# A change to a kernel

A Trainium2 kernel in Tile for eight cores. Each change is traced through the code before it is run; then its result is given, and at the end why.

## The inputs

From the reference program:

~~~python
kernel_name = 'mk_seq_preln_d1_jaxref_r8_c4ad2c'
~~~

The reference program's inputs, by name, type and shape, before any split over the cores:

~~~text
L0_attn_x: bfloat16 [8, 512, 128]
L0_attn_Wq: bfloat16 [128, 16, 64]
L0_attn_bq: bfloat16 [16, 64]
L0_attn_Wk: bfloat16 [128, 16, 64]
L0_attn_bk: bfloat16 [16, 64]
L0_attn_Wv: bfloat16 [128, 16, 64]
L0_attn_bv: bfloat16 [16, 64]
L0_attn_Wo: bfloat16 [16, 64, 128]
L0_attn_bo: bfloat16 [128]
L0_attn_gamma: bfloat16 [128]
L0_attn_beta: bfloat16 [128]
L0_ffn_router_w: bfloat16 [64, 128]
L0_ffn_e_bias: bfloat16 [64]
L0_ffn_Wg: bfloat16 [64, 128, 64]
L0_ffn_Wu: bfloat16 [64, 128, 64]
L0_ffn_Wd: bfloat16 [64, 64, 128]
L0_ffn_SWg: bfloat16 [128, 128]
L0_ffn_SWu: bfloat16 [128, 128]
L0_ffn_SWd: bfloat16 [128, 128]
~~~

## The kernel

This version passes the check below. Lines that stand in the diff are not repeated here, as marked.

~~~python
import concourse.bass as bass
import concourse.tile as tile
from concourse import mybir
# ... lines 4 to 12 stand in the diff
    nc = tc.nc
    out = outs[0]
# ... lines 15 to 298 stand in the diff
~~~

## The check

Each version is built for the chip and then run in the instruction-level simulator with its race detector on. The run must end, and the outputs must be finite and agree with the reference within bounds. A version can fail by a data race, a semaphore race, a deadlock, NaN or inf, wrong values, a read of memory that it has not written, or a refusal by the build. The simulator fills memory that was never written with NaN and refuses most reads of bytes that still belong to an earlier tile. Tile gives a tile its slot at its first write; tiles of one tag take their slots in the order in which the code first writes them, while other ready work may be reordered; a deadlock over slots is found when the kernel is built.

## Change 1, to the kernel above

~~~diff
--- before.py
+++ after.py
@@ -4,9 +4,11 @@
 BF = mybir.dt.bfloat16
 F32 = mybir.dt.float32
 FH = mybir.dt.float16
+I32 = mybir.dt.int32
 ALU = mybir.AluOpType
 AF = mybir.ActivationFunctionType
 AX = mybir.AxisListType
+ET = mybir.EngineType
 def input_shard_spec():
     return {"L0_attn_x": (("core_a", "core_b", "hbm"), None, None)}
 def kernel(tc, ins, outs):
@@ -15,284 +17,411 @@
     I = {k[3:]: v for k, v in ins.items()}
     with tc.tile_pool(name="const", bufs=1) as const, tc.tile_pool(name="work", bufs=1) as work, \
             tc.tile_pool(name="rot", bufs=2) as rot:
-        xt = const.tile([128, 4, 128], BF, name="xt")
-        nc.sync.dma_start(out=xt[:], in_=I["attn_x"].rearrange("b (p t) d -> p (b t) d", t=4))
-        wq = const.tile([128, 1024], BF, name="wq")
-        nc.scalar.dma_start(out=wq[:], in_=I["attn_Wq"].rearrange("d h k -> d (h k)"))
-        wk = const.tile([128, 1024], BF, name="wk")
-        nc.sync.dma_start(out=wk[:], in_=I["attn_Wk"].rearrange("d h k -> d (h k)"))
-        bstk = const.tile([24, 128], BF, name="bstk")
-        for n, nm in enumerate(("attn_bq", "attn_bk", "attn_bv")):
-            nc.scalar.dma_start(out=bstk[8 * n:8 * n + 8, :], in_=I[nm].rearrange("(c h) k -> c (h k)", h=2))
-        wv = const.tile([128, 1024], BF, name="wv")
-        nc.sync.dma_start(out=wv[:], in_=I["attn_Wv"].rearrange("d h k -> d (h k)"))
-        wo = const.tile([128, 8, 128], BF, name="wo")
-        nc.sync.dma_start(out=wo[:], in_=I["attn_Wo"].rearrange("(c h) k d -> (h k) c d", h=2))
-        rwn = const.tile([64, 128], BF, name="rwn")
-        nc.sync.dma_start(out=rwn[:], in_=I["ffn_router_w"][:, :])
-        bc = {}
-        for nm, n in (("attn_bo", 128), ("attn_gamma", 128), ("attn_beta", 128), ("ffn_e_bias", 64)):
-            t = const.tile([128, n], BF, name="bc_" + nm)
-            nc.sync.dma_start(out=t[:], in_=I[nm][:].partition_broadcast(128))
-            bc[nm] = t
-        sg = const.tile([128, 128], BF, name="sg")
-        nc.sync.dma_start(out=sg[:], in_=I["ffn_SWg"][:, :])
-        su = const.tile([128, 128], BF, name="su")
-        nc.sync.dma_start(out=su[:], in_=I["ffn_SWu"][:, :])
-        sd = const.tile([128, 128], BF, name="sd")
-        nc.sync.dma_start(out=sd[:], in_=I["ffn_SWd"][:, :])
-        wg = const.tile([128, 64, 64], BF, name="wg")
-        wu = const.tile([128, 64, 64], BF, name="wu")
-        wd = const.tile([128, 32, 128], BF, name="wd")
-        for q in range(4):
-            e = slice(16 * q, 16 * q + 16)
-            nc.sync.dma_start(out=wg[:, e, :], in_=I["ffn_Wg"][e].rearrange("e h i -> h e i"))
-            nc.sync.dma_start(out=wu[:, e, :], in_=I["ffn_Wu"][e].rearrange("e h i -> h e i"))
-            nc.sync.dma_start(out=wd[:, 8 * q:8 * q + 8, :], in_=I["ffn_Wd"][e].rearrange("(c e) i h -> (e i) c h", e=2))
-        ident = const.tile([128, 128], BF, name="ident")
-        nc.gpsimd.memset(ident[:], 0.0)
-        nc.gpsimd.affine_select(out=ident[:], in_=ident[:], compare_op=ALU.not_equal, fill=1.0, base=0,
-                                pattern=[[-1, 128]], channel_multiplier=1)
-        identh = const.tile([128, 128], FH, name="identh")
-        nc.gpsimd.tensor_copy(out=identh[:], in_=ident[:])
-        identf = const.tile([128, 128], F32, name="identf")
-        nc.gpsimd.tensor_copy(out=identf[:], in_=ident[:])
-        epst = const.tile([128, 2], F32, name="epst")
-        nc.vector.memset(epst[:, 0:1], 1e-5)
-        nc.vector.memset(epst[:, 1:2], 1e-3)
-        V = const.tile([128, 4, 16, 65], FH, name="V")
-        nc.gpsimd.memset(V[:, :, :, 64:65], 1.0)
-        def layernorm_stats(src, eps, nm):
-            st = work.tile([128, 4, 6], F32, name="st_" + nm)
-            mv = work.tile([128, 4, 2], F32, name="mv_" + nm)
-            rs = work.tile([128, 4], F32, name="rs_" + nm)
-            for t in range(4):
-                nc.vector.bn_stats(out=st[:, t, :], in_=src[:, t, :])
-            for t in range(4):
-                nc.vector.bn_aggr(out=mv[:, t, :], in_=st[:, t, :])
-            nc.scalar.activation(out=rs[:], in_=mv[:, :, 1], func=AF.Sqrt, bias=epst[:, 0:1] if eps == 1e-5 else epst[:, 1:2])
-            nc.vector.reciprocal(out=rs[:], in_=rs[:])
-            return mv, rs
-        mv, rs = layernorm_stats(xt, 1e-5, "x")
-        h = const.tile([128, 4, 128], FH, name="h")
-        for t in range(4):
-            nc.vector.tensor_scalar(out=h[:, t, :], in0=xt[:, t, :], scalar1=mv[:, t, 0:1], scalar2=rs[:, t:t + 1],
-                                    op0=ALU.subtract, op1=ALU.mult)
-        hb = const.tile([128, 4, 128], F32, name="hb")
-        for t in range(4):
-            nc.gpsimd.tensor_scalar(out=hb[:, t, :], in0=xt[:, t, :], scalar1=mv[:, t, 0:1], scalar2=rs[:, t:t + 1],
-                                    op0=ALU.subtract, op1=ALU.mult)
-        nc.gpsimd.tensor_tensor(out=hb[:], in0=hb[:], in1=bc["attn_bo"][:].unsqueeze(1).to_broadcast([128, 4, 128]), op=ALU.add)
-        xb = const.tile([128, 4, 128], F32, name="xb")
-        nc.gpsimd.tensor_tensor(out=xb[:], in0=xt[:], in1=bc["attn_beta"][:].unsqueeze(1).to_broadcast([128, 4, 128]), op=ALU.add)
-        hT = const.tile([128, 512], FH, name="hT")
-        bT = const.tile([128, 24], F32, name="bT")
-        rwT = const.tile([128, 64], BF, name="rwT")
-        ctx = const.tile([128, 4, 16, 64], FH, name="ctx")
-        ctxT = const.tile([128, 8, 512], FH, name="ctxT")
-        rden = const.tile([128, 16, 4], F32, name="rden")
-        with tc.psum_pool(name="ps_s", bufs=3) as ps_s, tc.psum_pool(name="ps_o", bufs=2) as ps_o:
-            p = ps_o.tile([128, 512], FH, tag="o")
-            for t in range(4):
-                nc.tensor.transpose(p[:, 128 * t:128 * t + 128], h[:, t, :], identh[:])
-            nc.vector.tensor_copy(out=hT[:], in_=p[:])
-            p = ps_o.tile([128, 512], BF, tag="o")
-            nc.tensor.transpose(p[:, 0:24], bstk[:], ident[0:24, 0:24])
-            nc.vector.tensor_copy(out=bT[:], in_=p[:, 0:24])
-            nc.tensor.transpose(p[:, 64:128], rwn[:], ident[0:64, 0:64])
-            nc.vector.tensor_copy(out=rwT[:], in_=p[:, 64:128])
-            def qk(j):
-                ps = ps_s.tile([128, 2, 512], F32, tag="s")
-                Q = rot.tile([128, 512], FH, tag="Q")
-                K = rot.tile([128, 512], FH, tag="K")
-                nc.tensor.matmul(ps[:, 0, :], lhsT=wq[:, 128 * j:128 * j + 128], rhs=hT[:], start=True, stop=True)
-                nc.tensor.matmul(ps[:, 1, :], lhsT=wk[:, 128 * j:128 * j + 128], rhs=hT[:], start=True, stop=True)
-                nc.vector.tensor_scalar(out=Q[:], in0=ps[:, 0, :], scalar1=bT[:, j:j + 1], scalar2=None, op0=ALU.add)
-                if j == 0:
-                    nc.scalar.activation(out=K[:], in_=ps[:, 1, :], func=AF.Identity, bias=bT[:, 8 + j:9 + j])
-                else:
-                    nc.vector.tensor_scalar(out=K[:], in0=ps[:, 1, :], scalar1=bT[:, 8 + j:9 + j], scalar2=None, op0=ALU.add)
-                return Q, K
-            def scores(j, Q, K):
-                P = rot.tile([128, 4, 2, 512], BF, tag="P")
+        fin = const.tile([128, 4, 128], BF, name="fin")
+        with tc.manual_schedule(engines={ET.PE, ET.Activation, ET.DVE, ET.Pool}):
+            body(tc, nc, I, const, work, rot, fin)
+        every = const.tile([128, 8, 512], BF, name="every")
+        with tc.collective(replica_groups=[list(range(8))], shared_outs=[every[:]], sems=1) as cc:
+            (recv,) = cc.sems
+            inc = cc.remote_dma_broadcast_einops(every[:], fin[:].rearrange("p t d -> p (t d)"), remote_sem=recv,
+                                                 repeat="R p f -> S p R f")
+            cc.wait_inc(recv, inc, acquire=[every[:]])
+        nc.sync.dma_start(out=out.rearrange("r (p t) d -> p r (t d)", t=4), in_=every[:])
+def body(tc, nc, I, const, work, rot, fin):
+    V_, S_, P_, T_ = nc.vector, nc.scalar, nc.gpsimd, nc.tensor
+    def load(name, shape, src, eng=nc.sync):
+        t = const.tile(shape, BF, name=name)
+        eng.dma_start(out=t[:], in_=src)
+        return t
+    xt = load("xt", [128, 4, 128], I["attn_x"].rearrange("b (p t) d -> p (b t) d", t=4))
+    wk = load("wk", [128, 1024], I["attn_Wk"].rearrange("d h k -> d (h k)"))
+    wq = load("wq", [128, 1024], I["attn_Wq"].rearrange("d h k -> d (h k)"))
+    bstk = const.tile([24, 128], BF, name="bstk")
+    for n, nm in enumerate(("attn_bq", "attn_bk", "attn_bv")):
+        nc.sync.dma_start(out=bstk[8 * n:8 * n + 8, :], in_=I[nm].rearrange("(c h) k -> c (h k)", h=2))
+    wv = load("wv", [128, 1024], I["attn_Wv"].rearrange("d h k -> d (h k)"))
+    bc = {}
+    for nm, n in (("attn_bo", 128), ("attn_beta", 128), ("attn_gamma", 128), ("ffn_e_bias", 64)):
+        bc[nm] = load("bc_" + nm, [128, n], I[nm][:].partition_broadcast(128))
+    wo = load("wo", [128, 8, 128], I["attn_Wo"].rearrange("(c h) k d -> (h k) c d", h=2))
+    rwn = load("rwn", [64, 128], I["ffn_router_w"][:, :])
+    sg = load("sg", [128, 128], I["ffn_SWg"][:, :])
+    su = load("su", [128, 128], I["ffn_SWu"][:, :])
+    sd = load("sd", [128, 128], I["ffn_SWd"][:, :])
+    wg = const.tile([128, 64, 64], BF, name="wg")
+    wu = const.tile([128, 64, 64], BF, name="wu")
+    wd = const.tile([128, 32, 128], BF, name="wd")
+    for q in range(4):
+        e = slice(16 * q, 16 * q + 16)
+        nc.sync.dma_start(out=wg[:, e, :], in_=I["ffn_Wg"][e].rearrange("e h i -> h e i"))
+        nc.sync.dma_start(out=wu[:, e, :], in_=I["ffn_Wu"][e].rearrange("e h i -> h e i"))
+        nc.sync.dma_start(out=wd[:, 8 * q:8 * q + 8, :], in_=I["ffn_Wd"][e].rearrange("(c e) i h -> (e i) c h", e=2))
+    epst = const.tile([128, 2], F32, name="epst")
+    V_.memset(epst[:, 0:1], 1e-5)
+    V_.memset(epst[:, 1:2], 1e-3)
+    zero = const.tile([128, 512], BF, name="zero")
+    V_.memset(zero[:], 0.0)
+    pre = const.tile([128, 2], F32, name="pre")
+    S_.activation(out=pre[:], in_=epst[:], func=AF.Ln)
+    S_.activation(out=pre[:], in_=pre[:], func=AF.Exp)
+    ident = const.tile([128, 128], BF, name="ident")
+    P_.memset(ident[:], 0.0)
+    P_.affine_select(out=ident[:], in_=ident[:], compare_op=ALU.not_equal, fill=1.0, base=0,
+                     pattern=[[-1, 128]], channel_multiplier=1)
+    identh = const.tile([128, 128], FH, name="identh")
+    P_.tensor_copy(out=identh[:], in_=ident[:])
+    V = [[const.tile([128, 8, 65], FH, name=f"V{s}{n}") for n in range(2)] for s in range(4)]
+    for s in range(4):
+        for n in range(2):
+            P_.memset(V[s][n][:, :, 64:65], 1.0)
+    identf = const.tile([128, 128], F32, name="identf")
+    P_.tensor_copy(out=identf[:], in_=ident[:])
+    def stats(src, nt, nm):
+        st = work.tile([128, nt, 6], F32, name="st_" + nm)
+        mv = work.tile([128, nt, 2], F32, name="mv_" + nm)
+        for t in range(nt):
+            V_.bn_stats(out=st[:, t, :], in_=src[:, t, :])
+        for t in range(nt):
+            V_.bn_aggr(out=mv[:, t, :], in_=st[:, t, :])
+        return mv
+    def rsqrt_act(mv, nt, ei, nm):
+        rs = work.tile([128, nt], F32, name="rs_" + nm)
+        S_.activation(out=rs[:], in_=mv[:, :, 1], func=AF.Ln, bias=epst[:, ei:ei + 1])
+        S_.activation(out=rs[:], in_=rs[:], func=AF.Exp, scale=-0.5)
+        return rs
+    def rsqrt_newton(mv, nt, eps, nm):
+        v = work.tile([128, nt], F32, name="nv_" + nm)
+        a = work.tile([128, nt], F32, name="na_" + nm)
+        rs = work.tile([128, nt], F32, name="rs_" + nm)
+        V_.tensor_scalar(out=v[:], in0=mv[:, :, 1], scalar1=eps, scalar2=None, op0=ALU.add)
+        V_.tensor_scalar(out=a[:].bitcast(I32), in0=v[:].bitcast(I32), scalar1=1, scalar2=None, op0=ALU.logical_shift_right)
+        V_.tensor_scalar(out=rs[:].bitcast(I32), in0=a[:].bitcast(I32), scalar1=-1, scalar2=0x5f3759df, op0=ALU.mult, op1=ALU.add)
+        for _ in range(3):
+            V_.scalar_tensor_tensor(out=a[:], in0=rs[:], scalar=-0.5, in1=rs[:], op0=ALU.mult, op1=ALU.mult)
+            V_.tensor_tensor(out=a[:], in0=a[:], in1=v[:], op=ALU.mult)
+            V_.scalar_tensor_tensor(out=rs[:], in0=a[:], scalar=1.5, in1=rs[:], op0=ALU.add, op1=ALU.mult)
+        return rs
+    ps_x_cm = tc.psum_pool(name="ps_x", bufs=1)
+    ps_x = ps_x_cm.__enter__()
+    ps_a_cm = tc.psum_pool(name="ps_a", bufs=2)
+    ps_a = ps_a_cm.__enter__()
+    warm = ps_a.tile([128, 2, 512], F32, tag="s")
+    for _ in range(11):
+        T_.matmul(warm[:, 0, :], lhsT=zero[:, 0:128], rhs=zero[:], start=True, stop=True)
+    mv0 = stats(xt, 4, "x")
+    rs0 = rsqrt_act(mv0, 4, 0, "x")
+    h = const.tile([128, 4, 128], FH, name="h")
+    hT = const.tile([128, 512], FH, name="hT")
+    ph = ps_x.tile([128, 512], FH, tag="t")
+    for t in range(4):
+        V_.tensor_scalar(out=h[:, t, :], in0=xt[:, t, :], scalar1=mv0[:, t, 0:1], scalar2=rs0[:, t:t + 1],
+                         op0=ALU.subtract, op1=ALU.mult)
+        T_.transpose(ph[:, 128 * t:128 * t + 128], h[:, t, :], identh[:])
+    bT = const.tile([128, 24], F32, name="bT")
+    V_.tensor_copy(out=hT[:, 0:256], in_=ph[:, 0:256])
+    V_.tensor_copy(out=hT[:, 256:512], in_=ph[:, 256:512])
+    pb = ps_x.tile([128, 512], BF, tag="o")
+    T_.transpose(pb[:, 0:24], bstk[:], ident[0:24, 0:24])
+    V_.tensor_copy(out=bT[:], in_=pb[:, 0:24])
+    rwT = const.tile([128, 64], BF, name="rwT")
+    hb = const.tile([128, 4, 128], F32, name="hb")
+    for t in range(4):
+        P_.tensor_scalar(out=hb[:, t, :], in0=xt[:, t, :], scalar1=mv0[:, t, 0:1], scalar2=rs0[:, t:t + 1],
+                         op0=ALU.subtract, op1=ALU.mult)
+    P_.tensor_tensor(out=hb[:], in0=hb[:], in1=bc["attn_bo"][:].unsqueeze(1).to_broadcast([128, 4, 128]), op=ALU.add)
+    xb = const.tile([128, 4, 128], F32, name="xb")
+    P_.tensor_tensor(out=xb[:], in0=xt[:], in1=bc["attn_beta"][:].unsqueeze(1).to_broadcast([128, 4, 128]), op=ALU.add)
+    K = [const.tile([128, 512], FH, name=f"K{j}") for j in range(8)]
+    Q = {}
+    P = {}
+    ctx = {}
+    ctxT = [[const.tile([128, 256], FH, name=f"ctxT{u}{j}") for j in range(8)] for u in range(2)]
+    rden = const.tile([128, 16, 4], F32, name="rden")
+    sc = {}
+    def kproj(j, on_act=False):
+        ps = ps_a.tile([128, 512], F32, tag="p", name="pk")
+        T_.matmul(ps[:], lhsT=wk[:, 128 * j:128 * j + 128], rhs=hT[:], start=True, stop=True)
+        if on_act:
+            S_.activation(out=K[j][:], in_=ps[:], func=AF.Identity, bias=bT[:, 8 + j:9 + j])
+        else:
+            V_.tensor_scalar(out=K[j][:], in0=ps[:], scalar1=bT[:, 8 + j:9 + j], scalar2=None, op0=ALU.add)
+    def qproj(u, j):
+        ps = ps_a.tile([128, 512], F32, tag="p", name="pq")
+        T_.matmul(ps[:, 0:256], lhsT=wq[:, 128 * j:128 * j + 128], rhs=hT[:, 256 * u:256 * u + 256], start=True, stop=True)
+        q = rot.tile([128, 256], FH, tag="Q", bufs=4, name="Q")
+        V_.tensor_scalar(out=q[:], in0=ps[:, 0:256], scalar1=bT[:, j:j + 1], scalar2=None, op0=ALU.add)
+        Q[u, j] = q
+    def vproj(s, n, on_act=False):
+        ps = ps_a.tile([128, 512], F32, tag="p", name="pv")
+        T_.matmul(ps[:], lhsT=hT[:, 128 * s:128 * s + 128], rhs=wv[:, 512 * n:512 * n + 512], start=True, stop=True)
+        o, i = V[s][n][:, :, 0:64], ps[:].rearrange("p (h k) -> p h k", k=64)
+        if on_act:
+            S_.copy(out=o, in_=i)
+        else:
+            V_.tensor_copy(out=o, in_=i)
+    def scores(m):
+        u, j, sp = m // 16, (m % 16) // 2, m % 2
+        ps = ps_a.tile([128, 2, 512], F32, tag="s", name="sc")
+        for s in range(2):
+            for a in range(2):
+                T_.matmul(ps[:, a, 256 * s:256 * s + 256],
+                          lhsT=K[j][64 * a:64 * a + 64, 128 * (2 * sp + s):128 * (2 * sp + s) + 128],
+                          rhs=Q[u, j][64 * a:64 * a + 64, :], start=True, stop=True)
+        sc[m] = ps
+    def expo(m):
+        p = rot.tile([128, 2, 2, 256], BF, tag="P", bufs=7, name="P")
+        S_.activation(out=p[:].rearrange("p a s q -> p a (s q)"), in_=sc.pop(m)[:], func=AF.Exp, scale=0.125)
+        P[m] = p
+    def pv(u, j):
+        po = ps_x.tile([128, 2, 2, 65], F32, tag="o", name="po")
+        for a in range(2):
+            for qt in range(2):
                 for s in range(4):
-                    ps = ps_s.tile([128, 2, 512], F32, tag="s")
-                    for a in range(2):
-                        nc.tensor.matmul(ps[:, a, :], lhsT=K[64 * a:64 * a + 64, 128 * s:128 * s + 128],
-                                         rhs=Q[64 * a:64 * a + 64, :], start=True, stop=True)
-                    nc.scalar.activation(out=P[:, s, :, :], in_=ps[:], func=AF.Exp, scale=0.125)
-                return P
-            def vproj(s):
-                ps = ps_s.tile([128, 2, 512], F32, tag="s")
-                for n in range(2):
-                    nc.tensor.matmul(ps[:, n, :], lhsT=hT[:, 128 * s:128 * s + 128], rhs=wv[:, 512 * n:512 * n + 512],
-                                     start=True, stop=True)
-                    nc.vector.tensor_copy(out=V[:, s, 8 * n:8 * n + 8, 0:64],
-                                          in_=ps[:, n, :].rearrange("p (h k) -> p h k", k=64))
-            def pv(j, P):
-                for a in range(2):
-                    hh = 2 * j + a
-                    po = ps_o.tile([128, 4, 65], F32, tag="o")
-                    for qt in range(4):
-                        for s in range(4):
-                            nc.tensor.matmul(po[:, qt, :], lhsT=P[:, s, a, 128 * qt:128 * qt + 128], rhs=V[:, s, hh, :],
-                                             start=(s == 0), stop=(s == 3))
-                    nc.vector.reciprocal(out=rden[:, hh, :], in_=po[:, :, 64])
-                    nc.vector.tensor_tensor(out=ctx[:, :, hh, :], in0=po[:, :, 0:64],
-                                            in1=rden[:, hh, :].unsqueeze(2).to_broadcast([128, 4, 64]), op=ALU.mult)
-                pt = ps_o.tile([128, 512], FH, tag="o")
-                for qt in range(4):
-                    nc.tensor.transpose(pt[:, 128 * qt:128 * qt + 128],
-                                        ctx[:, qt, 2 * j:2 * j + 2, :].rearrange("p h k -> p (h k)"), identh[:])
-                nc.vector.tensor_scalar(out=ctxT[:, j, :], in0=pt[:], scalar1=bT[:, 16 + j:17 + j], scalar2=None, op0=ALU.add)
-            QK = qk(0)
-            P = scores(0, *QK)
-            for s in range(4):
-                vproj(s)
-            QK = qk(1)
-            for j in range(8):
-                if j + 1 < 8:
-                    Pn = scores(j + 1, *QK)
-                if j + 2 < 8:
-                    QK = qk(j + 2)
-                pv(j, P)
-                P = Pn
-        x1 = const.tile([128, 4, 128], F32, name="x1")
-        h2 = const.tile([128, 4, 128], F32, name="h2")
-        h2T = const.tile([128, 512], BF, name="h2T")
-        h2L = const.tile([128, 512], BF, name="h2L")
-        y = work.tile([128, 4, 128], F32, name="y")
-        with tc.psum_pool(name="ps_a", bufs=1) as ps_a:
-            pa = ps_a.tile([128, 4, 128], F32, name="pa")
-            for qt in range(4):
-                for j in range(8):
-                    nc.tensor.matmul(pa[:, qt, :], lhsT=ctxT[:, j, 128 * qt:128 * qt + 128], rhs=wo[:, j, :],
-                                     start=(j == 0), stop=(j == 7))
-            for t in range(4):
-                nc.vector.tensor_tensor(out=y[:, t, :], in0=pa[:, t, :], in1=hb[:, t, :], op=ALU.add)
-            mv, rs = layernorm_stats(y, 1e-3, "y")
-            for t in range(4):
-                nc.vector.scalar_tensor_tensor(out=x1[:, t, :], in0=y[:, t, :], scalar=mv[:, t, 0:1], in1=bc["attn_gamma"][:],
-                                               op0=ALU.subtract, op1=ALU.mult)
-                nc.vector.scalar_tensor_tensor(out=x1[:, t, :], in0=x1[:, t, :], scalar=rs[:, t:t + 1], in1=xb[:, t, :],
-                                               op0=ALU.mult, op1=ALU.add)
-            mv, rs = layernorm_stats(x1, 1e-5, "z")
-            pt = ps_a.tile([128, 512], F32, name="pt")
-            for t in range(4):
-                nc.vector.tensor_scalar(out=h2[:, t, :], in0=x1[:, t, :], scalar1=mv[:, t, 0:1], scalar2=rs[:, t:t + 1],
+                    T_.matmul(po[:, a, qt, :], lhsT=P[16 * u + 2 * j + s // 2][:, a, s % 2, 128 * qt:128 * qt + 128],
+                              rhs=V[s][j // 4][:, (2 * j + a) % 8, :], start=(s == 0), stop=(s == 3))
+        r = rden[:, 8 * u + j, :].rearrange("p (a q) -> p a q", a=2)
+        V_.reciprocal(out=r, in_=po[:, :, :, 64])
+        c = rot.tile([128, 2, 2, 64], FH, tag="ctx", bufs=3, name="ctx")
+        V_.tensor_tensor(out=c[:].rearrange("p t a k -> p a t k"), in0=po[:, :, :, 0:64],
+                         in1=r.unsqueeze(3).to_broadcast([128, 2, 2, 64]), op=ALU.mult)
+        ctx[u, j] = c
+    def trc(u, j):
+        pt = ps_x.tile([128, 256], FH, tag="t", name="pt")
+        for qt in range(2):
+            T_.transpose(pt[:, 128 * qt:128 * qt + 128], ctx[u, j][:, qt, :, :].rearrange("p h k -> p (h k)"), identh[:])
+        V_.tensor_scalar(out=ctxT[u][j][:], in0=pt[:], scalar1=bT[:, 16 + j:17 + j], scalar2=None, op0=ALU.add)
+    pa = {}
+    def womm(u, js):
+        if u not in pa:
+            pa[u] = ps_a.tile([128, 2, 128], F32, tag="p", name="pa")
+        for j in js:
+            for qt in range(2):
+                T_.matmul(pa[u][:, qt, :], lhsT=ctxT[u][j][:, 128 * qt:128 * qt + 128], rhs=wo[:, j, :],
+                          start=(j == 0 and qt == 0), stop=(j == 7), skip_group_check=True)
+    x1 = [const.tile([128, 2, 128], F32, name=f"x1{u}") for u in range(2)]
+    h2T = [const.tile([128, 256], BF, name=f"h2T{u}") for u in range(2)]
+    cb = [const.tile([128, 32, 256], BF, name=f"cb{u}") for u in range(2)]
+    def chain(u):
+        y = work.tile([128, 2, 128], F32, name=f"y{u}")
+        h2 = work.tile([128, 2, 128], F32, name=f"h2{u}")
+        h2L = work.tile([128, 256], BF, name=f"h2L{u}")
+        sig = work.tile([128, 2, 64], F32, name=f"sig{u}")
+        sfc = work.tile([128, 2, 64], F32, name=f"sfc{u}")
+        st = {}
+        TT = V_.tensor_tensor
+        tl = lambda nm, *shape: work.tile([128, *shape], F32, name=f"{nm}{u}")
+        def rsq(mv, ei, nm):
+            return rsqrt_act(mv, 2, ei, nm) if u == 0 else rsqrt_newton(mv, 2, (1e-5, 1e-3)[ei], nm)
+        def c1():
+            TT(out=y[:], in0=pa[u][:], in1=hb[:, 2 * u:2 * u + 2, :], op=ALU.add)
+            st["mv"] = stats(y, 2, f"y{u}")
+        def c2():
+            st["rs"] = rsq(st["mv"], 1, f"y{u}")
+            for t in range(2):
+                V_.scalar_tensor_tensor(out=x1[u][:, t, :], in0=y[:, t, :], scalar=st["mv"][:, t, 0:1], in1=bc["attn_gamma"][:],
                                         op0=ALU.subtract, op1=ALU.mult)
-                nc.tensor.transpose(pt[:, 128 * t:128 * t + 128], h2[:, t, :], identf[:])
-            nc.scalar.copy(out=h2T[:], in_=pt[:])
-            nc.vector.tensor_tensor(out=h2L[:], in0=pt[:], in1=h2T[:], op=ALU.subtract)
-        with tc.psum_pool(name="ps_m", bufs=2) as ps_m, tc.psum_pool(name="ps_acc", bufs=1) as ps_acc:
-            acc = ps_acc.tile([128, 4, 128], F32, name="acc")
-            sig = work.tile([128, 4, 64], F32, name="sig")
-            sfc = work.tile([128, 4, 64], F32, name="sfc")
-            pl = ps_acc.tile([128, 4, 64], F32, name="pl")
-            for t in range(4):
-                nc.tensor.matmul(pl[:, t, :], lhsT=h2T[:, 128 * t:128 * t + 128], rhs=rwT[:], start=True, stop=False)
-                nc.tensor.matmul(pl[:, t, :], lhsT=h2L[:, 128 * t:128 * t + 128], rhs=rwT[:], start=False, stop=True)
-            nc.scalar.activation(out=sig[:], in_=pl[:], func=AF.Tanh, scale=0.5)
-            nc.vector.tensor_scalar(out=sig[:], in0=sig[:], scalar1=0.5, scalar2=0.5, op0=ALU.mult, op1=ALU.add)
-            nc.vector.tensor_tensor(out=sfc[:], in0=sig[:], in1=bc["ffn_e_bias"][:].unsqueeze(1).to_broadcast([128, 4, 64]), op=ALU.add)
-            S = sfc[:].rearrange("p t (g e) -> p (t g) e", e=8)
-            TT = nc.vector.tensor_tensor
-            hi1 = work.tile([128, 32, 4], F32, name="hi1")
-            lo1 = work.tile([128, 32, 4], F32, name="lo1")
-            hi2 = work.tile([128, 32, 2], F32, name="hi2")
-            m2 = work.tile([128, 32, 2], F32, name="m2")
-            l2 = work.tile([128, 32, 2], F32, name="l2")
-            hi3 = work.tile([128, 32], F32, name="hi3")
-            m3 = work.tile([128, 32], F32, name="m3")
-            l3 = work.tile([128, 32], F32, name="l3")
+        def c3():
+            for t in range(2):
+                V_.scalar_tensor_tensor(out=x1[u][:, t, :], in0=x1[u][:, t, :], scalar=st["rs"][:, t:t + 1],
+                                        in1=xb[:, 2 * u + t, :], op0=ALU.mult, op1=ALU.add)
+            st["mv2"] = stats(x1[u], 2, f"z{u}")
+        def c4():
+            st["rs2"] = rsq(st["mv2"], 0, f"z{u}")
+        def c5():
+            st["pt"] = ps_x.tile([128, 256], F32, tag="t", name="pt2")
+            for t in range(2):
+                V_.tensor_scalar(out=h2[:, t, :], in0=x1[u][:, t, :], scalar1=st["mv2"][:, t, 0:1], scalar2=st["rs2"][:, t:t + 1],
+                                 op0=ALU.subtract, op1=ALU.mult)
+                T_.transpose(st["pt"][:, 128 * t:128 * t + 128], h2[:, t, :], identf[:])
+        def c6():
+            V_.tensor_copy(out=h2T[u][:], in_=st["pt"][:])
+            TT(out=h2L[:], in0=st["pt"][:], in1=h2T[u][:], op=ALU.subtract)
+        def c7():
+            pl = ps_x.tile([128, 2, 64], F32, tag="t", name="pl")
+            for t in range(2):
+                T_.matmul(pl[:, t, :], lhsT=h2T[u][:, 128 * t:128 * t + 128], rhs=rwT[:], start=True, stop=False)
+                T_.matmul(pl[:, t, :], lhsT=h2L[:, 128 * t:128 * t + 128], rhs=rwT[:], start=False, stop=True)
+            if u == 0:
+                S_.activation(out=sig[:], in_=pl[:], func=AF.Exp, scale=-1.0)
+            else:
+                S_.activation(out=sig[:], in_=pl[:], func=AF.Tanh, scale=0.5)
+        def c8():
+            if u == 0:
+                V_.tensor_scalar(out=sig[:], in0=sig[:], scalar1=1.0, scalar2=None, op0=ALU.add)
+                V_.reciprocal(out=sig[:], in_=sig[:])
+            else:
+                V_.tensor_scalar(out=sig[:], in0=sig[:], scalar1=0.5, scalar2=0.5, op0=ALU.mult, op1=ALU.add)
+            TT(out=sfc[:], in0=sig[:], in1=bc["ffn_e_bias"][:].unsqueeze(1).to_broadcast([128, 2, 64]), op=ALU.add)
+        S = sfc[:].rearrange("p t (g e) -> p (t g) e", e=8)
+        hi1, lo1, hi2, m2, l2 = tl("hi1", 16, 4), tl("lo1", 16, 4), tl("hi2", 16, 2), tl("m2", 16, 2), tl("l2", 16, 2)
+        hi3, m3, l3 = tl("hi3", 16), tl("m3", 16), tl("l3", 16)
+        gs, m8, gr, gm = tl("gs", 2, 12), tl("m8", 2, 8), tl("gr", 2, 12), tl("gm", 2, 8)
+        msk, rep, m8b, cu, cs = tl("msk", 2, 64), tl("rep", 2, 64), tl("m8b", 2, 8), tl("cu", 2, 64), tl("cs", 2)
+        P_.memset(gs[:, :, 8:12], -1e30)
+        def c9():
             TT(out=hi1[:], in0=S[:, :, 0:4], in1=S[:, :, 4:8], op=ALU.max)
             TT(out=lo1[:], in0=S[:, :, 0:4], in1=S[:, :, 4:8], op=ALU.min)
             TT(out=hi2[:], in0=hi1[:, :, 0:2], in1=hi1[:, :, 2:4], op=ALU.max)
             TT(out=m2[:], in0=hi1[:, :, 0:2], in1=hi1[:, :, 2:4], op=ALU.min)
             TT(out=l2[:], in0=lo1[:, :, 0:2], in1=lo1[:, :, 2:4], op=ALU.max)
+        def c10():
             TT(out=l2[:], in0=l2[:], in1=m2[:], op=ALU.max)
             TT(out=hi3[:], in0=hi2[:, :, 0], in1=hi2[:, :, 1], op=ALU.max)
             TT(out=m3[:], in0=hi2[:, :, 0], in1=hi2[:, :, 1], op=ALU.min)
             TT(out=l3[:], in0=l2[:, :, 0], in1=l2[:, :, 1], op=ALU.max)
             TT(out=l3[:], in0=l3[:], in1=m3[:], op=ALU.max)
-            gs = work.tile([128, 4, 12], F32, name="gs")
-            nc.gpsimd.memset(gs[:, :, 8:12], -1e30)
-            m8 = work.tile([128, 4, 8], F32, name="m8")
-            gr = work.tile([128, 4, 12], F32, name="gr")
-            gm = work.tile([128, 4, 8], F32, name="gm")
             TT(out=gs[:, :, 0:8], in0=hi3[:].rearrange("p (t g) -> p t g", g=8), in1=l3[:].rearrange("p (t g) -> p t g", g=8), op=ALU.add)
-            for t in range(4):
-                nc.vector.max(out=m8[:, t, :], in_=gs[:, t, 0:8])
-            nc.vector.memset(m8[:, :, 4:8], -1e30)
-            for t in range(4):
-                nc.vector.match_replace(out=gr[:, t, :], in_to_replace=m8[:, t, :], in_values=gs[:, t, :], imm_value=1e30)
-            nc.vector.tensor_scalar(out=gm[:], in0=gr[:, :, 0:8], scalar1=1e30, scalar2=None, op0=ALU.is_equal)
-            msk = work.tile([128, 4, 64], F32, name="msk")
+        def c11():
+            for t in range(2):
+                V_.max(out=m8[:, t, :], in_=gs[:, t, 0:8])
+            V_.memset(m8[:, :, 4:8], -1e30)
+            for t in range(2):
+                V_.match_replace(out=gr[:, t, :], in_to_replace=m8[:, t, :], in_values=gs[:, t, :], imm_value=1e30)
+            V_.tensor_scalar(out=gm[:], in0=gr[:, :, 0:8], scalar1=1e30, scalar2=None, op0=ALU.is_equal)
             TT(out=msk[:].rearrange("p t (g e) -> p (t g) e", e=8), in0=S,
-               in1=gm[:].rearrange("p t g -> p (t g)").unsqueeze(2).to_broadcast([128, 32, 8]), op=ALU.mult)
-            rep = work.tile([128, 4, 64], F32, name="rep")
-            m8b = work.tile([128, 4, 8], F32, name="m8b")
-            for t in range(4):
-                nc.vector.max(out=m8b[:, t, :], in_=msk[:, t, :])
-            for t in range(4):
-                nc.vector.match_replace(out=rep[:, t, :], in_to_replace=m8b[:, t, :], in_values=msk[:, t, :], imm_value=-1e30)
-            cu = work.tile([128, 4, 64], F32, name="cu")
-            nc.vector.scalar_tensor_tensor(out=cu[:], in0=rep[:], scalar=-1e30, in1=sig[:], op0=ALU.is_equal, op1=ALU.mult)
-            cs = work.tile([128, 4], F32, name="cs")
-            nc.vector.reduce_sum(out=cs[:], in_=cu[:], axis=AX.X)
-            nc.vector.tensor_scalar(out=cs[:], in0=cs[:], scalar1=1e-20, scalar2=0.4, op0=ALU.add, op1=ALU.mult)
-            nc.vector.reciprocal(out=cs[:], in_=cs[:])
-            coef = work.tile([128, 4, 64], BF, name="coef")
-            TT(out=coef[:], in0=cu[:], in1=cs[:].unsqueeze(2).to_broadcast([128, 4, 64]), op=ALU.mult)
-            pc = ps_acc.tile([64, 512], BF, name="pc")
-            for t in range(4):
-                nc.tensor.transpose(pc[:, 128 * t:128 * t + 128], coef[:, t, :], ident[:])
-            cT = work.tile([64, 512], BF, name="cT")
-            nc.vector.tensor_copy(out=cT[:], in_=pc[:])
-            dco = nc.dram_tensor("dco", [64, 512], BF)
+               in1=gm[:].rearrange("p t g -> p (t g)").unsqueeze(2).to_broadcast([128, 16, 8]), op=ALU.mult)
+        def c12():
+            for t in range(2):
+                V_.max(out=m8b[:, t, :], in_=msk[:, t, :])
+            for t in range(2):
+                V_.match_replace(out=rep[:, t, :], in_to_replace=m8b[:, t, :], in_values=msk[:, t, :], imm_value=-1e30)
+            V_.scalar_tensor_tensor(out=cu[:], in0=rep[:], scalar=-1e30, in1=sig[:], op0=ALU.is_equal, op1=ALU.mult)
+            V_.reduce_sum(out=cs[:], in_=cu[:], axis=AX.X)
+        def c13():
+            V_.tensor_scalar(out=cs[:], in0=cs[:], scalar1=1e-20, scalar2=0.4, op0=ALU.add, op1=ALU.mult)
+            V_.reciprocal(out=cs[:], in_=cs[:])
+            coef = work.tile([128, 2, 64], BF, name=f"coef{u}")
+            TT(out=coef[:], in0=cu[:], in1=cs[:].unsqueeze(2).to_broadcast([128, 2, 64]), op=ALU.mult)
+            st["pc"] = ps_x.tile([64, 256], BF, tag="t", name="pc")
+            for t in range(2):
+                T_.transpose(st["pc"][:, 128 * t:128 * t + 128], coef[:, t, :], ident[:])
+        def c14():
+            cT = work.tile([64, 256], BF, name=f"cT{u}")
+            V_.tensor_copy(out=cT[:], in_=st["pc"][:])
+            dco = nc.dram_tensor(f"dco{u}", [64, 256], BF)
             nc.sync.dma_start(out=dco[:, :], in_=cT[:])
-            cb = const.tile([128, 32, 512], BF, name="cb")
             dv = dco[:, :].rearrange("(c a) t -> a c t", a=2)
-            for q in range(4):
+            for q in range(2):
                 for a in range(2):
-                    nc.sync.dma_start(out=cb[64 * a:64 * a + 64, 8 * q:8 * q + 8, :],
-                                      in_=dv[a, 8 * q:8 * q + 8, :].partition_broadcast(64))
-            first = [True]
-            def expert(gw, uw, dw, cbv, eng, last):
-                pg = ps_m.tile([128, 512], F32, tag="g")
-                pu = ps_m.tile([128, 512], F32, tag="u")
-                nc.tensor.matmul(pg[:], lhsT=gw, rhs=h2T[:], start=True, stop=True)
-                nc.tensor.matmul(pu[:], lhsT=uw, rhs=h2T[:], start=True, stop=True)
-                ga = rot.tile([128, 512], BF, tag="ga", bufs=3)
-                nc.scalar.activation(out=ga[:], in_=pg[:], func=AF.Silu)
-                hu = rot.tile([128, 512], BF, tag="hu", bufs=34)
-                nc.vector.tensor_tensor(out=hu[:], in0=ga[:], in1=pu[:], op=ALU.mult)
-                def down():
-                    hm = hu
-                    if cbv is not None:
-                        hm = rot.tile([128, 512], BF, tag="hm", bufs=4)
-                        eng.tensor_tensor(out=hm[:], in0=hu[:], in1=cbv, op=ALU.mult)
-                    for t in range(4):
-                        nc.tensor.matmul(acc[:, t, :], lhsT=hm[:, 128 * t:128 * t + 128], rhs=dw, start=first[0], stop=last,
-                                         skip_group_check=True)
-                        first[0] = False
-                return down
-            downs = [expert(sg[:], su[:], sd[:], None, None, False)]
-            LAG = 12
-            for c in range(32):
-                downs.append(expert(wg[:, 2 * c:2 * c + 2, :].rearrange("p e i -> p (e i)"),
-                                    wu[:, 2 * c:2 * c + 2, :].rearrange("p e i -> p (e i)"), wd[:, c, :], cb[:, c, :],
-                                    nc.gpsimd if c % 3 == 2 else nc.vector, c == 31))
-                if len(downs) > LAG:
-                    downs.pop(0)()
-            while downs:
-                downs.pop(0)()
-            fin = const.tile([128, 512], BF, name="fin")
-            nc.vector.tensor_tensor(out=fin[:], in0=acc[:].rearrange("p t d -> p (t d)"),
-                                    in1=x1[:].rearrange("p t d -> p (t d)"), op=ALU.add)
-        every = const.tile([128, 8, 512], BF, name="every")
-        with tc.collective(replica_groups=[list(range(8))], shared_outs=[every[:]], sems=1) as cc:
-            (recv,) = cc.sems
-            inc = cc.remote_dma_broadcast_einops(every[:], fin[:], remote_sem=recv, repeat="R p f -> S p R f")
-            cc.wait_inc(recv, inc, acquire=[every[:]])
-        nc.sync.dma_start(out=out.rearrange("r (p t) d -> p r (t d)", t=4), in_=every[:])
+                    nc.sync.dma_start(out=cb[u][64 * a:64 * a + 64, 16 * q:16 * q + 16, :],
+                                      in_=dv[a, 16 * q:16 * q + 16, :].partition_broadcast(64))
+        return [c1, c2, c3, c4, c5, c6, c7, c8, c9, c10, c11, c12, c13, c14]
+    def rwt():
+        pr = ps_x.tile([128, 64], BF, tag="t", name="prw")
+        T_.transpose(pr[:], rwn[:], ident[0:64, 0:64])
+        V_.tensor_copy(out=rwT[:], in_=pr[:])
+    kproj(0, on_act=True)
+    qproj(0, 0)
+    scores(0)
+    kproj(1)
+    qproj(0, 1)
+    extra = {m: [] for m in range(34)}
+    for m, (s, n) in {0: (0, 0), 1: (1, 0), 5: (0, 1), 6: (1, 1), 7: (2, 1), 8: (3, 1)}.items():
+        extra[m].append(lambda s=s, n=n: vproj(s, n))
+    extra[0].append(lambda: vproj(2, 0))
+    extra[1].append(lambda: vproj(3, 0, on_act=True))
+    extra[12].append(rwt)
+    extra[19].append(lambda: womm(0, range(8)))
+    ch0 = chain(0)
+    for n, m in enumerate((20, 21, 22, 22, 23, 24, 25, 26, 27, 28, 29, 30, 31, 31)):
+        extra[m].append(ch0[n])
+    def jm(m, lag):
+        m -= lag
+        return (m // 16, (m % 16) // 2) if 0 <= m < 32 and m % 2 == 0 else None
+    for m in range(32):
+        if m + 1 < 32:
+            scores(m + 1)
+        expo(m)
+        x = jm(m, -4)
+        if x:
+            if x[0] == 0:
+                kproj(x[1])
+            qproj(*x)
+        x = jm(m, 2)
+        if x:
+            pv(*x)
+        x = jm(m, 3)
+        if x:
+            trc(*x)
+            if x[0] == 1:
+                womm(1, [x[1]])
+        for f in extra[m]:
+            f()
+    ch1 = chain(1)
+    ps_a_box = {}
+    def moe_unit(u, c, act_copy, eng, last):
+        pm = ps_a_box["p"]
+        sh = c < 0
+        n = 1 if sh else 2
+        pg = pm.tile([128, 512], F32, tag="g", bufs=3, name="pg")
+        pu = pm.tile([128, 512], F32, tag="u", bufs=2, name="pu")
+        for i in range(n):
+            cc = 2 * c + i
+            gw = sg[:] if sh else wg[:, 2 * cc:2 * cc + 2, :].rearrange("p e i -> p (e i)")
+            T_.matmul(pg[:, 256 * i:256 * i + 256], lhsT=gw, rhs=h2T[u][:], start=True, stop=True)
+        for i in range(n):
+            cc = 2 * c + i
+            uw = su[:] if sh else wu[:, 2 * cc:2 * cc + 2, :].rearrange("p e i -> p (e i)")
+            T_.matmul(pu[:, 256 * i:256 * i + 256], lhsT=uw, rhs=h2T[u][:], start=True, stop=True)
+        w = 256 * n
+        ga = rot.tile([128, 512], BF, tag="ga", bufs=3, name="ga")
+        S_.activation(out=ga[:, 0:w], in_=pg[:, 0:w], func=AF.Silu)
+        hu = rot.tile([128, 512], BF, tag="hu", bufs=12, name="hu")
+        if act_copy:
+            uc = rot.tile([128, 512], BF, tag="uc", bufs=3, name="uc")
+            S_.copy(out=uc[:, 0:w], in_=pu[:, 0:w])
+            V_.tensor_tensor(out=hu[:, 0:w], in0=ga[:, 0:w], in1=uc[:, 0:w], op=ALU.mult)
+        else:
+            V_.tensor_tensor(out=hu[:, 0:w], in0=ga[:, 0:w], in1=pu[:, 0:w], op=ALU.mult)
+        st = {"hm": hu}
+        def mul():
+            hm = rot.tile([128, 512], BF, tag="hm", bufs=6, name="hm")
+            eng.tensor_tensor(out=hm[:], in0=hu[:], in1=cb[u][:, 2 * c:2 * c + 2, :].rearrange("p c t -> p (c t)"), op=ALU.mult)
+            st["hm"] = hm
+        def down():
+            for i in range(n):
+                dw = sd[:] if sh else wd[:, 2 * c + i, :]
+                for t in range(2):
+                    T_.matmul(acc[:, 2 * u + t, :], lhsT=st["hm"][:, 256 * i + 128 * t:256 * i + 128 * t + 128], rhs=dw,
+                              start=ps_a_box.pop("first", False), stop=last and i == n - 1, skip_group_check=True)
+        return (None if sh else mul), down
+    pv(1, 7)
+    trc(1, 7)
+    womm(1, [7])
+    ch1[0]()
+    ps_a_cm.__exit__(None, None, None)
+    ps_m_cm = tc.psum_pool(name="ps_m", bufs=1)
+    ps_a_box["p"] = ps_m_cm.__enter__()
+    acc = ps_a_box["p"].tile([128, 4, 128], F32, name="acc")
+    ps_a_box["first"] = True
+    muls, downs = [], []
+    def drain(nm, nd):
+        while len(muls) > nm:
+            f = muls.pop(0)
+            if f:
+                f()
+        while len(downs) > nd:
+            downs.pop(0)()
+    def finish(u):
+        V_.tensor_tensor(out=fin[:, 2 * u:2 * u + 2, :], in0=acc[:, 2 * u:2 * u + 2, :], in1=x1[u][:], op=ALU.add)
+    chq = ch1[1:]
+    for c in range(-1, 16):
+        f = moe_unit(0, c, True, V_ if c % 4 == 3 else P_, c == 15)
+        muls.append(f[0])
+        downs.append(f[1])
+        drain(1, 4)
+        if chq:
+            chq.pop(0)()
+    while chq:
+        chq.pop(0)()
+    for c in range(-1, 16):
+        f = moe_unit(1, c, c % 2 == 0, V_ if c % 2 or c >= 13 else P_, c == 15)
+        muls.append(f[0])
+        downs.append(f[1])
+        drain(3 if c < 12 else 1, 7 if c < 8 else 4)
+        if c == 6:
+            finish(0)
+    drain(0, 0)
+    finish(1)
+    ps_m_cm.__exit__(None, None, None)
+    ps_x_cm.__exit__(None, None, None)
~~~

### Trace

1. The diff, in order.
   - Names `I32` and `ET` are added.
   - `body` now runs under `tc.manual_schedule(engines={PE, Activation, DVE, Pool})`. `fin` becomes [128,4,128] and is broadcast through a rearranged view.
   - Loads are reordered. V, K and ctxT become separate tiles, and `zero`, `warm` and `pre` are new.
   - Reciprocal roots go through Ln/Exp (`rsqrt_act`) or a bit trick (`rsqrt_newton`).
   - PSUM: `ps_x` has one slot each for tags `t` and `o`; `ps_a` has two each for `s` and `p`; later `ps_m` has `g`, `u` and `acc`.
   - Attention runs as 32 half-steps with queries split in two halves `u`. The layer norms and the router are cut into c1..c14, for `u` = 0 interleaved through `extra`.
   - The expert part becomes `moe_unit` with `muls`/`downs` queues.

2. PSUM space. `t` is 1 bank and `o` is 1. `s` is [128,2,512] F32, 4096 bytes, 2 banks times 2 slots = 4. `p` is 1 bank times 2 = 2. The sum is 8, exactly the memory. Later `ps_a` is closed and `ps_m` takes g 3 + u 2 + acc 1 = 6, plus 2, again 8. The pools close in stack order. It fits.

3. Prologue. `zero` is memset before the 11 warm matmuls read it. `ph` is written by four transposes into separate columns, then copied to `hT`. `pb[:, 0:24]` is written before `bT` reads it. `V[s][n][:, :, 64:65]` is set to ones by Pool, and columns 0:64 by `vproj`. Both halves have writers before `pv` reads them. For n=0, `vproj` is called for s=0,1,2,3 at m=0 and 1, and `pv(0,0)` comes at m=2. For n=1, the last is m=8, and the first use is `pv(0,4)` at m=10. This closes.

4. `s` slots: does `scores(m+1)` before `expo(m)` starve? Warm takes one slot, `scores(0)` the other. `scores(1)` reuses warm's slot, which has only PE writes. `scores(2)` at m=1 reuses the slot of step 0, whose `expo(0)` was issued at m=0. The same holds at m=30 for `scores(31)`: the slot belongs to step 29. No cycle.

5. `Q` (bufs=4) and `P` (bufs=7). At m=12, `qproj(1,0)` is the ninth Q and takes the slot of the fifth, (0,4), last read by `scores(9)`, issued at m=8. `expo(9)` takes the slot of P[2], last read by `pv(0,1)` at m=4. Both close.

6. Tag `t` (one slot). `trc` fires at odd m. `pt2` is first written in c5 at m=23 after `trc(1,2)`; c6 at m=24 reads it; `trc(1,3)` at m=25 follows; `pl` in c7 comes after that and is read by ScalarE at once. `pc` in c13 and its copy c14 both sit in m=31, before `trc(1,7)`. The order is consistent.

7. Tag `p` (two slots), the place where long-lived tiles mix with short ones. In `womm`, `pa[u] = ps_a.tile([128, 2, 128], F32, tag="p", name="pa")`. `pa[1]` is created on the first `womm(1, [x[1]])`, when `jm(m, 3)` gives (1,0): m-3=16, so m=19. After that, in the same trip, `extra[19]` runs `womm(0, range(8))` and creates `pa[0]`. So at the end of m=19 the two slots hold `pa[1]` and `pa[0]`. `pa[1]` gets further accumulations through `womm(1, [7])` after the loop and is read only by `ch1[0]`.

8. Who needs a `p` slot next? At m=20, `jm(20, -4)` gives 24, so (1,4): `qproj(1,4)` runs, since `qproj(*x)` has no `x[0]` test. Its `ps_a.tile([128, 512], F32, tag="p", name="pq")` is a third live `p` tile. Could `pa[0]` be free by then? Its only reader is c1, `TT(out=y[:], in0=pa[u][:], ...)`, and `ch0[0]` is in `extra[20]`. In trip 20 the code order is `scores(21)`, `expo(20)`, `qproj(1,4)`, `pv(1,1)`, then `extra[20]`. c1 therefore follows `qproj(1,4)`.

9. The engines' orders. The matmul of `qproj(1,4)` waits for a slot. The slot of `pa[0]` is released only after c1 on VectorE. In VectorE's written order, `V_.tensor_scalar(out=q[:], in0=ps[:, 0:256], ...)` of that same `qproj` stands before c1, and it waits for the matmul. The other slot, `pa[1]`, needs TensorE work that stands behind the same matmul. So: matmul waits on c1, c1 stands behind the tensor_scalar, the tensor_scalar waits on the matmul. Is there a way out? Only if VectorE's c1 may be moved ahead. `manual_schedule` lists `ET.DVE` and `ET.PE`, which reads as keeping the written order on those engines; its definition is not printed. The Trainium skill states on its PSUM page that VectorE's queue is strict FIFO, so the chip itself gives no reordering once the order is set.

10. Check that earlier trips do not already free things: at m=18, `qproj(1,3)` uses `p` and its reader is issued at once, so both slots are free for m=19. The count is real: three live `p` tiles against two slots.

11. Remaining places. `moe_unit`: `hm` has 6 slots; at u=1, c<8 at most 8 downs wait with 3 muls pending, so 5 `hm` at most are live. `hu` has 12, enough. `acc` gets `start` once through `pop("first", False)`. The PSUM page's rule that a first matmul clears bits for the whole bank makes the other columns overwrite once and then add, as wanted. `womm` also starts only at j=0, qt=0, the first write for its bank. `finish(0)` at u=1, c=6 comes when the pending downs are c=0..6 of u=1, so all of u=0 is issued. Pool's `mul` reads and writes SBUF only. The root's integer step loses low bits in fp32, and three Newton rounds restore accuracy.

12. Weighing: sums, writers and accumulation hold. The one strong finding is tag `p` at m=20, where the order kept by the manual schedule closes a cycle over slots, on every run. Its only escape is a scheduler still free to lift c1. The forecast is a deadlock found at the build.

Verdict before the run: it deadlocks (chance of passing: 27 in 100).

### Result

The version deadlocked.

~~~text
concourse.bass_interp.DeadlockException: Deadlock detected!
Tile pq_782 (needed by I-783, InstMatmult from kernel.py::150) is waiting for a slot of tag 'p' of pool 'ps_a' (bufs=2); all of that tag's slots are held by pa_755, pa_758.
If the tiles on a line above must be live at the same time, raise bufs= for their tag or give some of them another tag.
Core 0, ins I-785, InstTensorScalarPtr from kernel.py::152 deadlocked waiting for instruction I-783, InstMatmult from kernel.py::150 to complete in instruction I-785
Core 0, ins I-787, InstMatmult from kernel.py::180 deadlocked waiting for instruction I-783, InstMatmult from kernel.py::150 to start in instruction I-787
Core 0, ins I-788, InstMatmult from kernel.py::180 deadlocked waiting for instruction I-787, InstMatmult from kernel.py::180 to start in instruction I-788
Core 0, ins I-789, InstMatmult from kernel.py::180 deadlocked waiting for instruction I-788, InstMatmult from kernel.py::180 to start in instruction I-789
Core 0, ins I-793, InstMatmult from kernel.py::180 deadlocked waiting for instruction I-792, InstMatmult from concourse/kernels
~~~

## Trying a fix

Step 8 found it, and step 9 closed the cycle. Tile `pq_782` is `qproj(1, 4)`'s; the holders `pa_755` and `pa_758` are `pa[1]` and `pa[0]`. I-783 is its matmul, and I-785 its bias add. The message is cut at its last line. `ch0[0]` must precede trip 20.

~~~diff
--- before.py
+++ after.py
@@ -324,5 +324,5 @@
     extra[19].append(lambda: womm(0, range(8)))
     ch0 = chain(0)
-    for n, m in enumerate((20, 21, 22, 22, 23, 24, 25, 26, 27, 28, 29, 30, 31, 31)):
+    for n, m in enumerate((19, 21, 22, 22, 23, 24, 25, 26, 27, 28, 29, 30, 31, 31)):
         extra[m].append(ch0[n])
     def jm(m, lag):
~~~

In `extra[19]`, `womm(0, range(8))` stands first and c1 now follows, so `pa[0]` is released before `qproj(1, 4)`. Its slot then serves the four remaining `qproj` calls, each read at once, while `pa[1]` keeps the other. No space total changes, and the recounted `t`, `hu` and `hm` slots suffice. The remaining risk is numeric, in the expert part or the integer root, which the deadlock kept from running. Chance of passing: 85 in 100.

The patched version passed the check.

The run confirms that with c1 in trip 19 `pa[0]` frees its slot in time, and no second fault showed; it was not run on a chip. The patch cures the fault. The cause's "must precede trip 20" is too strong: on VectorE c1 need only stand before the bias add of `qproj(1, 4)`, the instruction that waits for I-783, or `pa[1]` be created after c1. What is given up is the one-trip gap between `womm(0, range(8))` and c1 on VectorE.

## Why change 1 failed

The message gives the rule: a tile waits while all slots of its tag are held. Under a kept order, the read that frees a slot must not stand behind anything that waits for the first write of the tile that needs it, and neither may the work which that read itself waits for. Before the change, `pa` had a tag of its own, beside `pt`, in a PSUM pool opened after attention, so no short projection tile shared its tag, and no `manual_schedule` fixed the engines' order.

On a chip. The build stops while the instructions are being ordered, so no program exists and nothing reaches a chip.

The trace in hindsight. Steps 7 to 9 decided it and hold. Step 9 rested on a guess, that `manual_schedule` "reads as keeping the written order", since its definition is not printed; the chain I-783, I-787, I-788 bears it out for TensorE. The doubt left open in step 12, a scheduler lifting c1, is settled: no such move saved the build. The trace named no second fault, and the patched version, with c1 one trip earlier, passed.

To carry over. When a software-pipelined loop under a manual schedule mixes a long-lived accumulator with short tiles in one PSUM tag, list the live tiles per trip and check, engine by engine, that each slot's releasing read and the work it needs can run without the tile that must reuse that slot. Writing the read before that tile's first write is the simple way.
